# A change to a kernel

A Trainium2 kernel in raw Bass. Each change is traced through the code before it is run; then its result is given, and at the end why.

## The inputs

From the reference program:

~~~python
kernel_name = 'mk_gnn_resnorm_d2_gnn_r32_285f93'
~~~

The reference program's inputs, by name, type and shape:

~~~text
x: float32 [50000, 64]
src: int32 [50000]
dst: int32 [50000]
edge_attr_64: float32 [50000, 64]
L0_gnn_Wq: float32 [3, 64, 64]
L0_gnn_bq: float32 [3, 64]
L0_gnn_Wk: float32 [3, 64, 64]
L0_gnn_bk: float32 [3, 64]
L0_gnn_Wv: float32 [3, 64, 64]
L0_gnn_bv: float32 [3, 64]
L0_gnn_We: float32 [3, 64, 64]
L0_gnn_Ws: float32 [3, 64, 64]
L0_gnn_bs: float32 [3, 64]
L0_gnn_ln_gamma: float32 [2, 64]
L0_gnn_ln_beta: float32 [2, 64]
L1_gnn_Wq: float32 [64, 64]
L1_gnn_Wk: float32 [64, 64]
L1_gnn_Wv: float32 [64, 64]
L1_gnn_Wo: float32 [64, 64]
~~~

## The kernel

This version passes the check below. Parts that the changes do not touch are left out, as marked.

~~~python
from contextlib import ExitStack
import concourse.bass as bass
from concourse import mybir
F32 = mybir.dt.float32
BF16 = mybir.dt.bfloat16
I32 = mybir.dt.int32
ALU = mybir.AluOpType
ACT = mybir.ActivationFunctionType
AX = mybir.AxisListType
P = 128
D = 64
C = 4
MAPC = 14
NODEC = 8
# ... lines 15 to 19 left out
class Half:
    def __init__(self, i, par):
        self.i, self.par = i, par
        self.k = 2 * i + par
    def plus(self, off):
        n = self.par + off
        return Half(self.i + n // 2, n % 2)
    def exists(self, halves):
        return not isinstance(self.k, int) or 0 <= self.k < halves
    def cols(self):
        return bass.ds(self.k * C, C)
class Signal:
    def __init__(self, sem, halves, step=1, layers=LAYERS):
        self.sem, self.halves, self.step, self.layers = sem, halves, step, layers
    def at(self, layer, k, n=None):
        before = self.halves * sum(x < layer for x in self.layers)
        return k * self.step + (before * self.step + (self.step if n is None else n))
class Landing:
    def __init__(self, sems, halves, step=16, layers=LAYERS):
        self.sem, self.halves, self.step, self.layers = sems, halves, step, layers
    def at(self, layer, i):
        before = self.halves // 2 * sum(x < layer for x in self.layers)
# ... lines 42 to 45 left out
def after(eng, signal, layer, h):
    wait(eng, signal.sem, signal.at(layer, h.k))
def landed(eng, landing, layer, h):
    wait(eng, landing.sem[h.par], landing.at(layer, h.i))
def run(eng, halves, step, lo, hi):
    start, stop = 2, (halves - 3) // 2
    for s in range(lo, 2 * start):
        step(Half(s // 2, s % 2))
    with eng.Fori(start, stop) as i:
        step(Half(i, 0))
        step(Half(i, 1))
    for s in range(2 * stop, hi + 1):
        step(Half(s // 2, s % 2))
def stage(fn, h, off, halves):
    h = h.plus(off)
    if h.exists(halves):
        fn(h)
def gnn_kernel(nc, x, src, dst, edge_attr, Wq, bq, Wk, bk, Wv, bv, We, Ws, bs, gamma, beta, Wq1, Wk1, Wv1, Wo1, out):
    N, E = x.shape[0], src.shape[0]
    COLS = -(-E // (P * 2 * C)) * 2 * C
    HALVES = COLS // C
# ... lines 67 to 76 left out
    NH = D // HEADW
# ... lines 78 to 83 left out
    x0_d = nc.dram_tensor("x_at_dst", (EP, D), F32, kind="Internal").ap()
# ... lines 85 to 89 left out
    with ExitStack() as ctx:
        def sb(name, shape, dt=F32):
            return ctx.enter_context(nc.sbuf_tensor(name, shape, dt))
        def sem(name):
            return ctx.enter_context(nc.semaphore(name))
        def signal(name, layers=LAYERS, step=1):
            return Signal(sem(name), HALVES, step, layers)
        def landing(name, layers=LAYERS, step=16):
            return Landing([sem(name + "_a"), sem(name + "_b")], HALVES, step, layers)
        def event(name, layers=LAYERS, step=1):
            return Signal(sem(name), 1, step, layers)
        feats = sb("feats", [P, COLS, D])
# ... lines 102 to 105 left out
        pen = sb("pen", [P, COLS])
        lead = sb("lead", [P, COLS])
        leadend = sb("leadend", [P, COLS])
        ownlast = sb("ownlast", [P, COLS])
        out_i = sb("out_i", [P, COLS], I32)
        M = sb("M", [P, NH, COLS + 1])
        S = sb("S", [P, NH, COLS + 1])
# ... lines 113 to 125 left out
        fix = sb("fix", [P, D])
# ... lines 127 to 133 left out
        xs = sb("xs", [P, 2, C, D])
        fT = sb("fT", [P, 2, C * P])
        xT = sb("xT", [P, 2, 2 * P])
        qs = sb("qs", [P, 2, C, 2 * D])
        alpha = sb("alpha", [P, 2, NH * C])
        dif = sb("dif", [P, 2, 2, NH * C])
        ex = sb("ex", [P, 2, 2, NH * C])
        acc = sb("acc", [P, 2 * C, D])
        cen = sb("cen", [P, 2, C, D])
        var = sb("var", [P, 2, C])
        rstd = sb("rstd", [P, 2, C])
        x0 = sb("x0", [P, 2, C, D])
        yout = sb("yout", [P, 2, C, D])
        oidx = sb("oidx", [P, 2, C], I32)
        leadx = sb("leadx", [P, C, D])
        prod = sb("prod", [P, C, D])
        alphac = sb("alphac", [P, NH * C])
        dif0 = sb("dif0", [P, NH * C])
        pv = sb("pv", [P, C, D])
        carry = sb("carry", [P, D])
        stot = sb("stot", [P, NH * C])
        sinv = sb("sinv", [P, NH * C])
        t1 = sb("t1", [P, C, D])
        t2 = sb("t2", [P, C, D])
        t3 = sb("t3", [P, C, D])
        ez = sb("ez", [P, C, D])
# ... lines 160 to 162 left out
        mean = sb("mean", [P, C])
        hmax = sb("hmax", [P, C])
        esum = sb("esum", [P, C])
        lns = sb("lns", [P, C])
        lnv = sb("lnv", [P, C])
        rmask = sb("rmask", [P, C])
        psT = [ctx.enter_context(nc.psum_tensor(f"psT{i}", [P, 512], F32)) for i in (0, 1)]
        psX = [ctx.enter_context(nc.psum_tensor(f"psX{i}", [P, 512], F32)) for i in (0, 1)]
        psKV = [ctx.enter_context(nc.psum_tensor(f"psKV{i}", [P, 512], F32)) for i in (0, 1)]
        psQ = [ctx.enter_context(nc.psum_tensor(f"psQ{i}", [P, 512], F32)) for i in (0, 1)]
        with ExitStack() as tmp:
            def ts(name, shape, dt=F32):
                return tmp.enter_context(nc.sbuf_tensor(name, shape, dt))
# ... lines 176 to 209 left out
            with nc.Block() as block:
                @block.sync
                def _(sp):
# ... lines 213 to 225 left out
                    for off, tile in ((1, cur), (2, nxt), (0, prv)):
                        sp.dma_start(tile[:, :], dpad[off:off + EP].rearrange("(p j) -> p j", p=P)).then_inc(shifted, 16)
# ... lines 228 to 258 left out
                def _(dve):
# ... lines 260 to 287 left out
                    tt, tsc = nc.vector.tensor_tensor, nc.vector.tensor_scalar
# ... lines 289 to 315 left out
                    nc.vector.tensor_copy(flagrows[:, 2, :], ends[:, 1:2].broadcast_to([P, R])).then_inc(flags_made, 1)
# ... lines 317 to 319 left out
        with ExitStack() as tmp:
            def ts(name, shape, dt=F32):
                return tmp.enter_context(nc.sbuf_tensor(name, shape, dt))
# ... lines 323 to 370 left out
            with nc.Block() as block:
                @block.sync
                def _(sp):
                    W1 = MAPH // 2
                    for phase in (0, 1):
                        def ring(i, par):
                            cols = bass.ds((2 * i + par) * MAPC, MAPC)
                            wait(sp, map_done[par], (i + phase * W1) * (16 * MAPC))
                            if phase == 0:
                                sp.dma_start(mapidx[:, par, :], end_i[:, cols]).then_inc(map_in[par], 16)
                                sp.dma_start(mapval[:, par, :], pos_i[:, cols]).then_inc(map_in[par], 16)
# ... lines 382 to 386 left out
                            sp.dma_start(mapidx[:, par, :], src_i[:, cols]).then_inc(map_in[par], 16)
# ... lines 388 to 480 left out
                def _(dve):
                    LINKS = 14
                    tt, tsc = nc.vector.tensor_tensor, nc.vector.tensor_scalar
                    wide = [P, NODEC, D]
                    def body(i, pars, parts):
# ... lines 486 to 491 left out
                        for t in range(4):
                            for p in pars:
# ... lines 494 to 499 left out
                                if t == 2:
                                    m = nsmall[:, p, 0, :]
                                    link(nc.vector.reduce_max(m, h, AX.X))
                                    tt(h, h, m.unsqueeze(2).broadcast_to(wide), ALU.subtract).then_inc(n_z.sem, 1)
                            if t == 2:
                                for p in pars:
                                    n_ez.wait(dve, i, 0, p)
                                    nc.vector.reduce_sum(nsmall[:, p, 1, :], nb[:, p], AX.X).then_inc(n_es.sem, 1)
                            for p in pars:
# ... lines 509 to 515 left out
                                tt(ncen[:, p], h, nsmall[:, p, 1, :].unsqueeze(2).broadcast_to(wide), ALU.subtract).then_inc(n_cen.sem, 1)
                            for p in pars:
                                n_rstd.wait(dve, i, t, p)
                                wait(dve, nst[t][p], i * 16)
                                tt(nval[:, p, t], ncen[:, p], nrstd[:, p, :].unsqueeze(2).broadcast_to(wide), ALU.mult).then_inc(n_val.sem, 1)
# ... lines 521 to 524 left out
        lead_x, xs_ready = signal("lead_x", (1, 2, 3)), signal("xs_ready", (1, 2, 3))
        gathered, gathered_x = landing("gathered", step=16 * C), landing("gathered_x", (0,), 16 * C)
        edges_in, x0_in = landing("edges_in", (0, 1, 2), 32), landing("x0_in", (2,))
        acc_out, skip_out, rows_out = landing("acc_out"), landing("skip_out", (0, 1, 2)), landing("rows_out", (0, 1, 2))
# ... lines 529 to 531 left out
        prod_done, alpha_done, floor_done = signal("prod_done"), signal("alpha_done"), signal("floor_done", (3,))
        max_done, dif0_done, dif_ready, exp_ready = (signal(s) for s in ("max_done", "dif0_done", "dif_ready", "exp_ready"))
        sum_done, pv_done, seps_done, sinv_done = signal("sum_done"), signal("pv_done"), signal("seps_done"), signal("sinv_done")
        carried, acc_step = signal("carried", (3,), C), signal("acc_step", step=C)
        norm_done, added, relu_done = signal("norm_done"), signal("added"), signal("relu_done", (0, 1, 2))
        agT_made, agT_ready, wo_ready = signal("agT_made", (3,)), signal("agT_ready", (3,)), signal("wo_ready", (3,))
        hmax_done, z_ready, ez_ready, esum_ready = (signal(s, (2,)) for s in ("hmax_done", "z_ready", "ez_ready", "esum_ready"))
        ln_ready, lsm_done, res_done = (signal(s, (2,)) for s in ("ln_ready", "lsm_done", "res_done"))
        res_ready = signal("res_ready", (3,))
        fsum_done, mean_done, cen_ready, rmask_done = (signal(s) for s in ("fsum_done", "mean_done", "cen_ready", "rmask_done"))
        square_done, lnv_done, rstd_ready, value_ready = (signal(s) for s in ("square_done", "lnv_done", "rstd_ready", "value_ready"))
        oidx_ready = signal("oidx_ready", (3,))
        fix_preset, fix_ready, fix_in, fix_out = event("fix_preset"), event("fix_ready"), sem("fix_in"), event("fix_out", step=16)
# ... lines 545 to 554 left out
        cG, cA, cR = sb("cG", [R, P + 1]), sb("cA", [R, P + 1]), sb("cR", [D, P + 1])
        rm, ra, rmF, rf, rt = (sb("r_" + s, [P, R]) for s in ("m", "a", "mF", "f", "t"))
        rx = sb("rx", [P, 2, D])
        fa, fb, fc, fcen = (sb("f_" + s, [P, D]) for s in ("a", "b", "c", "cen"))
        faggT = sb("f_T", [D, P])
        fsm = sb("fsm", [P, 8])
        init = sb("init", [P, D])
        for l in LAYERS:
            H = NH if l == 3 else 1
            F = D // H
            RL = D + H
            SCALE = float(F) ** -0.5
            lag = 3 if l == 3 else 2
            G = 2 * D if l < 3 else D
            def heads(tile, n=C):
                return tile[:, 0:H * n].rearrange("p (h c) -> p h c", h=H)
            def over_features(small):
                return small.rearrange("p h c -> p c h").unsqueeze(3).broadcast_to([P, C, H, F])
            def split(t):
                return t.rearrange("p c (h f) -> p c h f", h=H)
            def wide(small):
                return small.unsqueeze(2).broadcast_to([P, C, D])
            def link_from(eng, semaphore, start):
                n = [start]
# ... lines 579 to 583 left out
            with nc.Block() as block:
                @block.sync
                def _(sp):
                    def load(h):
                        after(sp, transposed, l, h.plus(-2))
                        for lo, hi, t in ((0, SPLIT, edge_attr[0:SPLIT * COLS, :]), (SPLIT, P, etail_d)):
                            e = t.rearrange("(p j) d -> p j d", j=COLS)
                            sp.dma_start(T[lo:hi, h.par, :, 1, :], e[:, h.cols(), :]).then_inc(edges_in.sem[h.par], 16)
                    def load_x0(h):
                        after(sp, res_done, l, h.plus(-2))
                        sp.dma_start(x0[:, h.par, :, :], by_edge(x0_d)[:, h.cols(), :]).then_inc(x0_in.sem[h.par], 16)
                    def keep(h):
                        landed(sp, gathered_x, l, h)
                        sp.dma_start(by_edge(x0_d)[:, h.cols(), :], xs[:, h.par, :, :]).then_inc(x0_out.sem[h.par], 16)
                    def store(h):
                        if l < 3:
                            after(sp, qs_ready, l, h)
                            sp.dma_start(by_edge(skip_d)[:, h.cols(), :], qs[:, h.par, :, D:2 * D]).then_inc(skip_out.sem[h.par], 16)
                        after(sp, acc_step, l, h)
                        sp.dma_start(by_edge(acc_d)[:, h.cols(), :], acc[:, h.par * C:(h.par + 1) * C, :]).then_inc(acc_out.sem[h.par], 16)
                    def store_value(h):
                        after(sp, value_ready, l, h)
                        sp.dma_start(by_edge(rows[l + 1][N:N + EP, :])[:, h.cols(), :], feats[:, h.cols(), :]).then_inc(rows_out.sem[h.par], 16)
                    def step(h):
                        if l < 3:
                            stage(load, h, 2, HALVES)
                        if l == 2:
                            stage(load_x0, h, 0, HALVES)
                        if l == 0:
                            stage(keep, h, 1, HALVES)
                        stage(store, h, -1, HALVES)
                        if l < 3:
                            stage(store_value, h, -2, HALVES)
                    run(sp, HALVES, step, -2, HALVES + 1)
                    for landing_ in (acc_out, skip_out, rows_out, x0_out):
                        if l in landing_.layers:
                            for p in (0, 1):
                                landed(sp, landing_, l, Half(HALVES // 2 - 1, p))
                @block.gpsimd
                def _(pool):
                    bound = pool.to_reg(N - 1 if l == 0 else N + EP - 1)
                    last_node = pool.to_reg(N - 1)
                    last_pos = pool.to_reg(EP - 1)
                    last_row = pool.to_reg(N + EP - 1)
                    def gather_rows(tile, table, index, bnd, semaphore):
                        nc.gpsimd.indirect_dma_start(tile, None, table, bass.IndirectOffsetOnAxis(index, 0),
                                                     bounds_check=bnd, oob_is_err=False).then_inc(semaphore, 16)
                    def scatter_rows(table, index, tile, bnd, semaphore):
                        nc.gpsimd.indirect_dma_start(table, bass.IndirectOffsetOnAxis(index, 0), tile, None,
                                                     bounds_check=bnd, oob_is_err=False).then_inc(semaphore, 16)
                    def gather(h):
                        after(pool, transposed, l, h.plus(-2))
                        after(pool, idx_ready, l, h)
                        if l == 0:
                            landed(pool, x0_out, l, h.plus(-2))
                        pool.sem_inc(pool_step, 1)
                        for c in range(C):
                            gather_rows(T[:, h.par, c, 0, :] if l < 3 else T3[:, h.par, c, :], rows[l], idxr[:, h.par, 0, c:c + 1], bound, gathered.sem[h.par])
                            if l == 0:
                                gather_rows(xs[:, h.par, c, :], rows[0], idxr[:, h.par, 1, c:c + 1], bound, gathered_x.sem[h.par])
                    def scatter(h):
                        after(pool, oidx_ready, l, h)
                        after(pool, value_ready, l, h)
# ... lines 647 to 649 left out
                    def step(h):
                        stage(gather, h, 2, HALVES)
                        if l == 3:
                            stage(scatter, h, -lag, HALVES)
                    run(pool, HALVES, step, -2, HALVES + lag - 1)
                    for p in (0, 1):
                        for landing_ in (acc_out, skip_out, out_done, rows_out):
                            if l in landing_.layers:
                                landed(pool, landing_, l, Half(HALVES // 2 - 1, p))
# ... lines 659 to 666 left out
                    if l < 3:
                        scatter_rows(rows[l + 1], lead_i[:, 1:2], fix[:, :], last_row, fix_out.sem)
                    else:
                        scatter_rows(out, lead_i[:, 2:3], fix[:, :], last_node, fix_out.sem)
                    pool.wait_ge(fix_out.sem, at(fix_out, l))
                @block.tensor
                def _(pe):
                    def transposes(h):
                        p = h.par
                        landed(pe, gathered, l, h)
                        if l < 3:
                            landed(pe, edges_in, l, h)
                        if l == 0:
                            landed(pe, gathered_x, l, h)
                        else:
                            after(pe, xs_ready, l, h)
                        after(pe, fT_ready, l, h.plus(-2))
                        if l < 3:
                            after(pe, xT_ready, l, h.plus(-2))
# ... lines 686 to 691 left out
                        for g in range(2):
                            o = psX[p][:, g * P:(g + 1) * P] if l < 3 else psT[p][:, (2 + g) * P:(3 + g) * P]
                            ins = nc.tensor.transpose(o, xs[:, p, 2 * g:2 * g + 2, :].rearrange("p c d -> p (c d)"), ident[:, :])
                        ins.then_inc(transposed.sem, 1)
                    def products(h):
                        p = h.par
                        after(pe, prod_done, l, h.plus(-2))
                        after(pe, pv_done, l, h.plus(-2))
                        after(pe, fT_ready, l, h)
                        if l < 3:
                            nc.tensor.matmul(psKV[p][:, :], ones3[:, :], bias3[:, l, 0, :, :], start=True, stop=False)
                            for c in range(C):
                                ins = nc.tensor.matmul(psKV[p][:, c * P:(c + 1) * P], fT[:, p, c * P:(c + 1) * P], wkv[:, l, :],
                                                       start=False, stop=(c == C - 1))
                        else:
                            for g in range(2):
                                ins = nc.tensor.matmul(psKV[p][:, g * 2 * P:(g + 1) * 2 * P], fT[:, p, g * P:(g + 1) * P], wkv1[:, :, :],
                                                       start=True, stop=True)
                        ins.then_inc(kv_ready.sem, 1)
                        after(pe, qs_ready, l, h.plus(-2))
                        if l < 3:
                            after(pe, xT_ready, l, h)
                            nc.tensor.matmul(psQ[p][:, :], ones3[:, :], bias3[:, l, 1, :, :], start=True, stop=False)
                        for g in range(2):
                            w = xT[:, p, g * P:(g + 1) * P] if l < 3 else fT[:, p, (2 + g) * P:(3 + g) * P]
                            ins = nc.tensor.matmul(psQ[p][:, g * 2 * G:(g + 1) * 2 * G], w, wqs[:, l, :, :] if l < 3 else wq1[:, :, :],
                                                   start=(l == 3), stop=(l == 3 or g == 1))
                        ins.then_inc(q_ready.sem, 1)
                    def agg_out(h):
                        after(pe, norm_done, l, h)
                        after(pe, agT_ready, l, h.plus(-1))
                        for g in range(2):
                            ins = nc.tensor.transpose(psX[0][:, g * P:(g + 1) * P],
                                                      t1[:, 2 * g:2 * g + 2, :].rearrange("p c d -> p (c d)"), ident[:, :])
                        ins.then_inc(agT_made.sem, 1)
                        after(pe, agT_ready, l, h)
                        after(pe, added, l, h.plus(-1))
                        for g in range(2):
                            ins = nc.tensor.matmul(psX[1][:, g * P:(g + 1) * P], agT[:, g * P:(g + 1) * P], wo1[:, :, :],
# ... lines 731 to 738 stand in the diff
                    pe.wait_ge(ends_ready.sem, at(ends_ready, l))
                    for j, t in enumerate((rm, ra, rmF, rf)):
                        ins = nc.tensor.transpose(psT[0][0:RL, j * P:(j + 1) * P], t[:, 0:RL], ident[:, :])
                    ins.then_inc(ends_T.sem, 1)
                    pe.wait_ge(tot_ready.sem, at(tot_ready, l))
                    nc.tensor.transpose(psT[1][:, 0:RL], ctile["t"][0:RL, :], ident[0:RL, 0:RL]).then_inc(tot_T.sem, 1)
                    if l == 3:
                        pe.wait_ge(f_agg.sem, at(f_agg, l))
                        nc.tensor.transpose(psX[0][0:D, 0:P], fa[:, :], ident[:, :]).then_inc(f_aggT.sem, 1)
                        pe.wait_ge(f_aggTs.sem, at(f_aggTs, l))
                        nc.tensor.matmul(psX[1][:, 0:D], faggT[0:D, :], wo1[0:D, 0, :], start=True, stop=True).then_inc(f_wo.sem, 1)
                    else:
                        pe.wait_ge(fix_ready.sem, at(fix_ready, l))
                        nc.tensor.transpose(psX[0][0:D, 0:P], fix[:, :], ident[:, :]).then_inc(fix_T.sem, 1)
                        pe.wait_ge(init_ready.sem, at(init_ready, l))
                        nc.tensor.transpose(psX[1][:, 0:D], cR[0:D, 1:P + 1], ident[0:D, 0:D]).then_inc(init_T.sem, 1)
                @block.scalar
                def _(act):
                    def evacuate(h):
                        p = h.par
                        after(act, transposed, l, h)
                        after(act, kv_ready, l, h.plus(-2))
                        after(act, q_ready, l, h.plus(-2))
                        nc.scalar.copy(fT[:, p, :], psT[p][:, :]).then_inc(fT_ready.sem, 1)
                        if l < 3:
                            nc.scalar.copy(xT[:, p, :], psX[p][:, 0:2 * P]).then_inc(xT_ready.sem, 1)
                    def indices(h):
                        p = h.par
                        landed(act, gathered, l, h.plus(-2))
                        if l == 0:
                            landed(act, gathered_x, l, h.plus(-2))
                            nc.scalar.copy(idxr[:, p, 1, :], dst_i[:, h.cols()])
                        nc.scalar.copy(idxr[:, p, 0, :], (src_i if l == 0 else row_i)[:, h.cols()]).then_inc(idx_ready.sem, 1)
                    def queries(h):
                        p = h.par
                        after(act, q_ready, l, h)
                        after(act, added if l < 3 else prod_done, l, h.plus(-2))
                        if l < 3:
                            landed(act, skip_out, l, h.plus(-2))
                        nc.scalar.copy(qs[:, p, :, 0:G], psQ[p][:, 0:C * G].rearrange("p (c d) -> p c d", c=C)).then_inc(qs_ready.sem, 1)
                    def residual(h):
                        after(act, xs_ready, l, h)
                        after(act, added, l, h.plus(-2))
                        nc.scalar.copy(x0[:, h.par, :, :], xs[:, h.par, :, :]).then_inc(res_ready.sem, 1)
                    def variance(h):
                        p = h.par
                        after(act, cen_ready, l, h)
                        after(act, value_ready, l, h.plus(-2))
                        for c in range(C):
                            ins = nc.scalar.activation(junk[:, c, :], cen[:, p, c, :], ACT.Square, accum_out=var[:, p, c:c + 1])
# ... lines 789 to 791 left out
                        after(act, lnv_done, l, h)
                        nc.scalar.activation(rstd[:, p, :], lnv[:, :], ACT.Exp, scale=-0.5).then_inc(rstd_ready.sem, 1)
                    def exponentials(h):
                        p = h.par
                        after(act, dif_ready, l, h)
                        after(act, acc_step, l, h.plus(-2))
                        nc.scalar.activation(ex[:, p, :, 0:H * C], dif[:, p, :, 0:H * C], ACT.Exp, scale=SCALE).then_inc(exp_ready.sem, 1)
                    def aggregate(h):
                        after(act, agT_made, l, h)
                        after(act, wo_ready, l, h.plus(-1))
                        nc.scalar.copy(agT[:, :], psX[0][:, 0:2 * P]).then_inc(agT_ready.sem, 1)
                    def log_softmax(h):
                        after(act, z_ready, l, h)
                        nc.scalar.activation(ez[:, :, :], t1[:, :, :], ACT.Exp).then_inc(ez_ready.sem, 1)
# ... lines 806 to 821 stand in the diff
                    act.wait_ge(w_ready.sem, at(w_ready, l))
                    link(nc.scalar.activation(ctile["e1"][0:RL, :], ctile["d1"][0:RL, :], ACT.Exp, scale=SCALE))
                    nc.scalar.activation(ctile["e2"][0:RL, :], ctile["d2"][0:RL, :], ACT.Exp, scale=SCALE).then_inc(w_exp.sem, 1)
                    act.wait_ge(m_ready.sem, at(m_ready, l))
                    link(nc.scalar.activation(ctile["e1"][0:RL, :], ctile["d1"][0:RL, :], ACT.Exp, scale=SCALE))
                    nc.scalar.activation(ctile["e2"][0:RL, :], ctile["d2"][0:RL, :], ACT.Exp, scale=SCALE).then_inc(m_exp.sem, 1)
                    if l == 2:
                        act.wait_ge(f_z.sem, at(f_z, l))
                        nc.scalar.activation(fc[:, :], fa[:, :], ACT.Exp).then_inc(f_ez.sem, 1)
                        act.wait_ge(f_es.sem, at(f_es, l))
                        nc.scalar.activation(fsm[:, 1:2], fsm[:, 0:1], ACT.Ln).then_inc(f_ln.sem, 1)
                    act.wait_ge(f_cen.sem, at(f_cen, l))
                    nc.scalar.activation(fc[:, :], fcen[:, :], ACT.Square, accum_out=fsm[:, 4:5]).then_inc(f_sq.sem, 1)
                    act.wait_ge(f_sq.sem, at(f_sq, l))
                    nc.scalar.activation(fsm[:, 5:6], fsm[:, 4:5], ACT.Ln, bias=eps[:, 0:1], scale=1.0 / D).then_inc(f_lv.sem, 1)
                    act.wait_ge(f_lv.sem, at(f_lv, l))
                    nc.scalar.activation(fsm[:, 6:7], fsm[:, 5:6], ACT.Exp, scale=-0.5).then_inc(f_rstd.sem, 1)
                    chain["act"] = n[0]
# ... lines 840 to 896 stand in the diff
                                                                     ALU.mult, ALU.add)
                            else:
                                tt(carry[:, :].rearrange("p (h f) -> p h f", h=H), before.rearrange("p (h f) -> p h f", h=H),
                                   decay[:, :, c:c + 1].broadcast_to([P, H, F]), ALU.mult).then_inc(carried.sem, 1)
# ... lines 901 to 973 stand in the diff
                    lm = leadend[:, :].unsqueeze(1).broadcast_to([P, H, COLS])
                    link(tt(big[:, 0:H, :], M[:, 0:H, 1:COLS + 1], lm, ALU.mult))
                    link(nc.vector.reduce_sum(fsm[:, 0:H], big[:, 0:H, :], AX.X))
                    hb = [P, H, F]
                    def spread(tile, small):
                        link(nc.vector.tensor_copy(tile[:, 0:D].rearrange("p (h f) -> p h f", h=H), small.unsqueeze(2).broadcast_to(hb)))
                        link(nc.vector.tensor_copy(tile[:, D:RL], small))
                    spread(rmF, fsm[:, 0:H])
                    link(nc.vector.tensor_copy(fsm[:, 4:4 + H], M[:, 0:H, COLS:COLS + 1].rearrange("p h o -> p (h o)")))
                    spread(rm, fsm[:, 4:4 + H])
                    link(tt(big[:, 0:H, :], S[:, 0:H, 1:COLS + 1], lm, ALU.mult))
                    link(nc.vector.memset(rf[:, :], 0.0))
                    link(nc.vector.memset(rx[:, :, :], 0.0))
                    nc.vector.reduce_sum(rf[:, D:RL], big[:, 0:H, :], AX.X).then_inc(fix_preset.sem, 1)
                    dve.wait_ge(fix_preset.sem, at(fix_preset, l))
                    link(nc.vector.tensor_copy(ra[:, 0:D], acc[:, 2 * C - 1, :]))
                    link(nc.vector.tensor_copy(ra[:, D:RL], S[:, 0:H, COLS:COLS + 1].rearrange("p h o -> p (h o)")))
# ... lines 991 to 999 left out
                    link(nc.vector.tensor_tensor_scan(g1, c["wpen"], c["m"], NEVER, ALU.add, ALU.max))
                    link(tt(c["t"], g0, c["wpen"], ALU.add))
                    link(tt(c["d1"], c["t"], g1, ALU.subtract))
                    tt(c["d2"], c["m"], g1, ALU.subtract).then_inc(w_ready.sem, 1)
                    dve.wait_ge(w_exp.sem, at(w_exp, l))
                    link(tt(c["t"], c["e2"], c["a"], ALU.mult))
                    link(nc.vector.tensor_tensor_scan(cA[0:RL, 1:P + 1], c["e1"], c["t"], 0.0, ALU.mult, ALU.add))
                    link(tt(c["a"], g0, c["cpen"], ALU.add))
                    link(tt(c["t"], c["a"], c["mF"], ALU.max))
                    link(tt(c["d1"], c["a"], c["t"], ALU.subtract))
                    tt(c["d2"], c["mF"], c["t"], ALU.subtract).then_inc(m_ready.sem, 1)
                    dve.wait_ge(m_exp.sem, at(m_exp, l))
                    link(tt(c["a"], cA[0:RL, 0:P], c["e1"], ALU.mult))
                    link(tt(c["m"], c["f"], c["e2"], ALU.mult))
                    tt(c["t"], c["a"], c["m"], ALU.add).then_inc(tot_ready.sem, 1)
                    dve.wait_ge(tot_T.sem, at(tot_T, l))
                    link(tsc(fsm[:, 0:H], psT[1][:, D:RL], ends[:, 1:2], 1.0e-9 if l == 3 else None, ALU.add,
# ... lines 1017 to 1023 left out
                    else:
                        nc.vector.tensor_copy(fa[:, :], fb[:, :]).then_inc(f_agg.sem, 1)
                        dve.wait_ge(f_aggT.sem, at(f_aggT, l))
                        nc.vector.tensor_copy(faggT[0:D, :], psX[0][0:D, 0:P]).then_inc(f_aggTs.sem, 1)
                        dve.wait_ge(f_wo.sem, at(f_wo, l))
                        link(tt(fb[:, :], psX[1][:, 0:D], fix[:, :], ALU.add))
                    if l == 2:
                        link(nc.vector.reduce_max(fsm[:, 0:1], fb[:, :], AX.X))
                        tsc(fa[:, :], fb[:, :], fsm[:, 0:1], None, ALU.subtract).then_inc(f_z.sem, 1)
                        dve.wait_ge(f_ez.sem, at(f_ez, l))
                        nc.vector.reduce_sum(fsm[:, 0:1], fc[:, :], AX.X).then_inc(f_es.sem, 1)
# ... lines 1035 to 1039 left out
                    tsc(fcen[:, :], fb[:, :], fsm[:, 3:4], None, ALU.subtract).then_inc(f_cen.sem, 1)
                    dve.wait_ge(f_rstd.sem, at(f_rstd, l))
                    tsc(fix[:, :], fcen[:, :], fsm[:, 6:7], ends[:, 0:1], ALU.mult, ALU.mult).then_inc(fix_ready.sem, 1)
                    if l < 3:
# ... lines 1044 to 1046 left out
                        nc.vector.tensor_tensor_scan(cR[:, 0:P][:, ::-1], ctile["noend"][0:D, ::-1], ctile["a"][0:D, ::-1], 0.0,
                                                     ALU.mult, ALU.add).then_inc(init_ready.sem, 1)
# ... lines 1049 to 1073 left out
~~~

## The check

Each version is built for the chip and then run in the instruction-level simulator with its race detector on. The run must end, and the outputs must be finite and agree with the reference within bounds. A version can fail by a data race, a semaphore race, a deadlock, NaN or inf, wrong values, a read of memory that it has not written, or a refusal by the build. The simulator fills memory that was never written with NaN and refuses most reads of bytes that still belong to an earlier tile.

## Change 1, to the kernel above

~~~diff
--- before.py
+++ after.py
@@ -731,8 +731,8 @@
                                                    start=True, stop=True)
                         ins.then_inc(wo_ready.sem, 1)
                     def step(h):
+                        stage(products, h, 0, HALVES)
                         stage(transposes, h, 1, HALVES)
-                        stage(products, h, 0, HALVES)
                         if l == 3:
                             stage(agg_out, h, -1, HALVES)
                     run(pe, HALVES, step, -1, HALVES)
@@ -806,16 +806,17 @@
                         after(act, esum_ready, l, h)
                         nc.scalar.activation(lns[:, :], esum[:, :], ACT.Ln).then_inc(ln_ready.sem, 1)
                     def step(h):
+                        stage(queries, h, 0, HALVES)
                         stage(evacuate, h, 1, HALVES)
                         stage(indices, h, 3, HALVES)
-                        stage(queries, h, 0, HALVES)
-                        stage(variance, h, -lag, HALVES)
-                        stage(exponentials, h, 0, HALVES)
                         if l == 2:
                             stage(log_softmax, h, -1, HALVES)
                         if l == 3:
+                            stage(aggregate, h, -1, HALVES)
+                        stage(variance, h, -lag, HALVES)
+                        stage(exponentials, h, 0, HALVES)
+                        if l == 3:
                             stage(residual, h, 0, HALVES)
-                            stage(aggregate, h, -1, HALVES)
                     act.preload_act_table_set("natural_log_exp_and_others")
                     run(act, HALVES, step, -3, HALVES + lag - 1)
                     link, n = link_from(act, s_link, chain.get("act", 0))
@@ -840,57 +841,65 @@
                 @block.vector
                 def _(dve):
                     tt, tsc = nc.vector.tensor_tensor, nc.vector.tensor_scalar
+                    def kv_of(h):
+                        return psKV[h.par][:, :].rearrange("p (c d) -> p c d", c=C)
+                    def lead_part(h):
+                        after(dve, xs_ready, l, h.plus(-1))
+                        tt(leadx[:, :, :], wide(lead[:, h.cols()]), fix[:, :].unsqueeze(1).broadcast_to([P, C, D]), ALU.mult).then_inc(lead_x.sem, 1)
                     def inputs(h):
-                        p = h.par
-                        after(dve, xs_ready, l, h.plus(-1))
                         after(dve, transposed, l, h.plus(-2))
                         if l == 3:
                             after(dve, res_ready, l, h.plus(-2))
-                        tt(leadx[:, :, :], wide(lead[:, h.cols()]), fix[:, :].unsqueeze(1).broadcast_to([P, C, D]), ALU.mult).then_inc(lead_x.sem, 1)
                         after(dve, lead_x, l, h)
-                        tt(xs[:, p, :, :], leadx[:, :, :], feats[:, h.cols(), :], ALU.add).then_inc(xs_ready.sem, 1)
-                    def scores(h):
-                        p, j = h.par, h.k * C
-                        kv = psKV[p][:, :].rearrange("p (c d) -> p c d", c=C)
+                        tt(xs[:, h.par, :, :], leadx[:, :, :], feats[:, h.cols(), :], ALU.add).then_inc(xs_ready.sem, 1)
+                    def qk_product(h):
                         after(dve, kv_ready, l, h)
                         after(dve, qs_ready, l, h)
-                        tt(prod[:, :, :], kv[:, :, 0:D], qs[:, p, :, 0:D], ALU.mult).then_inc(prod_done.sem, 1)
-                        a = heads(alpha[:, p, :])
+                        tt(prod[:, :, :], kv_of(h)[:, :, 0:D], qs[:, h.par, :, 0:D], ALU.mult).then_inc(prod_done.sem, 1)
+                    def scores(h):
                         after(dve, prod_done, l, h)
-                        nc.vector.reduce_sum(a.rearrange("p h c -> p c h"), split(prod[:, :, :]), AX.X).then_inc(alpha_done.sem, 1)
+                        nc.vector.reduce_sum(heads(alpha[:, h.par, :]).rearrange("p h c -> p c h"), split(prod[:, :, :]), AX.X).then_inc(alpha_done.sem, 1)
+                    def maxima(h):
+                        j, am = h.k * C, heads(alpha[:, h.par, :])
                         after(dve, alpha_done, l, h)
-                        am = a
                         if l == 3:
                             am = heads(alphac[:, :])
-                            tsc(am, a, -1.0e9 / SCALE, None, ALU.max).then_inc(floor_done.sem, 1)
+                            tsc(am, heads(alpha[:, h.par, :]), -1.0e9 / SCALE, None, ALU.max).then_inc(floor_done.sem, 1)
                             after(dve, floor_done, l, h)
                         for hd in range(H):
                             ins = nc.vector.tensor_tensor_scan(M[:, hd, bass.ds(j + 1, C)], pen[:, h.cols()], am[:, hd, :],
                                                                M[:, hd, bass.ds(j, 1)], ALU.add, ALU.max)
                         ins.then_inc(max_done.sem, 1)
+                    def decays(h):
                         after(dve, max_done, l, h)
                         after(dve, dif_ready, l, h.plus(-1))
-                        tt(heads(dif0[:, :]), M[:, 0:H, bass.ds(j, C)], pen[:, h.cols()].unsqueeze(1).broadcast_to([P, H, C]),
+                        tt(heads(dif0[:, :]), M[:, 0:H, bass.ds(h.k * C, C)], pen[:, h.cols()].unsqueeze(1).broadcast_to([P, H, C]),
                            ALU.add).then_inc(dif0_done.sem, 1)
+                    def exponents(h):
+                        p, m = h.par, M[:, 0:H, bass.ds(h.k * C + 1, C)]
                         after(dve, exp_ready, l, h.plus(-2))
                         after(dve, dif0_done, l, h)
-                        tt(heads(dif[:, p, 0, :]), heads(dif0[:, :]), M[:, 0:H, bass.ds(j + 1, C)], ALU.subtract)
-                        tt(heads(dif[:, p, 1, :]), a, M[:, 0:H, bass.ds(j + 1, C)], ALU.subtract).then_inc(dif_ready.sem, 1)
-                    def sums(h):
+                        tt(heads(dif[:, p, 0, :]), heads(dif0[:, :]), m, ALU.subtract)
+                        tt(heads(dif[:, p, 1, :]), heads(alpha[:, p, :]), m, ALU.subtract).then_inc(dif_ready.sem, 1)
+                    def totals(h):
                         p, j = h.par, h.k * C
                         decay, weight = heads(ex[:, p, 0, :]), heads(ex[:, p, 1, :])
-                        v = psKV[p][:, :].rearrange("p (c d) -> p c d", c=C)[:, :, D:2 * D]
                         after(dve, exp_ready, l, h)
                         for hd in range(H):
                             ins = nc.vector.tensor_tensor_scan(S[:, hd, bass.ds(j + 1, C)], decay[:, hd, :], weight[:, hd, :],
                                                                S[:, hd, bass.ds(j, 1)], ALU.mult, ALU.add)
                         ins.then_inc(sum_done.sem, 1)
+                    def weighted(h):
+                        after(dve, exp_ready, l, h)
                         after(dve, acc_step, l, h.plus(-1))
-                        tt(split(pv[:, :, :]), split(v), over_features(weight), ALU.mult).then_inc(pv_done.sem, 1)
-                        after(dve, pv_done, l, h)
-                        landed(dve, acc_out, l, h.plus(-2))
-                        for c in range(C):
+                        tt(split(pv[:, :, :]), split(kv_of(h)[:, :, D:2 * D]), over_features(heads(ex[:, h.par, 1, :])), ALU.mult).then_inc(pv_done.sem, 1)
+                    def accumulate(c):
+                        def piece(h):
+                            p, decay = h.par, heads(ex[:, h.par, 0, :])
                             before = acc[:, (p * C + c - 1) % (2 * C), :]
+                            if c == 0:
+                                after(dve, pv_done, l, h)
+                                landed(dve, acc_out, l, h.plus(-2))
                             wait(dve, acc_step.sem, acc_step.at(l, h.k, c))
                             if l < 3:
                                 ins = nc.vector.scalar_tensor_tensor(acc[:, p * C + c, :], before, decay[:, 0, c:c + 1], pv[:, c, :],
@@ -901,73 +910,86 @@
                                 wait(dve, carried.sem, carried.at(l, h.k, c + 1))
                                 ins = tt(acc[:, p * C + c, :], carry[:, :], pv[:, c, :], ALU.add)
                             ins.then_inc(acc_step.sem, 1)
+                        return piece
+                    acc0, acc1, acc2, acc3 = (accumulate(c) for c in range(C))
+                    def divisors(h):
                         after(dve, sum_done, l, h)
+                        after(dve, sinv_done, l, h.plus(-1))
+                        tsc(heads(stot[:, :]), S[:, 0:H, bass.ds(h.k * C + 1, C)], 1.0e-9 if l == 3 else 0.0, None, ALU.add).then_inc(seps_done.sem, 1)
+                    def inverses(h):
                         after(dve, norm_done, l, h.plus(-1))
-                        total = S[:, 0:H, bass.ds(j + 1, C)]
-                        tsc(heads(stot[:, :]), total, 1.0e-9 if l == 3 else 0.0, None, ALU.add).then_inc(seps_done.sem, 1)
                         after(dve, seps_done, l, h)
                         nc.vector.reciprocal(heads(sinv[:, :]), heads(stot[:, :])).then_inc(sinv_done.sem, 1)
+                    def aggregates(h):
+                        p = h.par
                         after(dve, sinv_done, l, h)
                         after(dve, acc_step, l, h)
                         if l == 3:
                             after(dve, agT_made, l, h.plus(-1))
                         tt(split(t1[:, :, :]), split(acc[:, p * C:(p + 1) * C, :]), over_features(heads(sinv[:, :])), ALU.mult).then_inc(norm_done.sem, 1)
-                        if l < 3:
-                            finish(h)
-                    def finish(h):
-                        p = h.par
+                    def skip_added(h):
                         if l < 3:
                             after(dve, norm_done, l, h)
-                            tt(t2[:, :, :], t1[:, :, :], qs[:, p, :, D:2 * D], ALU.add).then_inc(added.sem, 1)
-                            after(dve, added, l, h)
-                            tsc(t3[:, :, :], t2[:, :, :], 0.0, None, ALU.max).then_inc(relu_done.sem, 1)
-                            after(dve, relu_done, l, h)
+                            tt(t2[:, :, :], t1[:, :, :], qs[:, h.par, :, D:2 * D], ALU.add).then_inc(added.sem, 1)
                         else:
                             after(dve, wo_ready, l, h)
                             after(dve, res_ready, l, h)
-                            tt(t3[:, :, :], psX[1][:, 0:C * D].rearrange("p (c d) -> p c d", c=C), x0[:, p, :, :], ALU.add).then_inc(added.sem, 1)
-                            after(dve, added, l, h)
-                        if l == 2:
-                            nc.vector.reduce_max(hmax[:, :], t3[:, :, :], AX.X).then_inc(hmax_done.sem, 1)
-                            after(dve, hmax_done, l, h)
-                            tt(t1[:, :, :], t3[:, :, :], wide(hmax[:, :]), ALU.subtract).then_inc(z_ready.sem, 1)
-                            after(dve, ez_ready, l, h)
-                            nc.vector.reduce_sum(esum[:, :], ez[:, :, :], AX.X).then_inc(esum_ready.sem, 1)
-                            after(dve, ln_ready, l, h)
-                            tt(t2[:, :, :], t1[:, :, :], wide(lns[:, :]), ALU.subtract).then_inc(lsm_done.sem, 1)
-                            after(dve, lsm_done, l, h)
-                            landed(dve, x0_in, l, h)
-                            tt(t3[:, :, :], t2[:, :, :], x0[:, p, :, :], ALU.add).then_inc(res_done.sem, 1)
-                            after(dve, res_done, l, h)
+                            tt(t3[:, :, :], psX[1][:, 0:C * D].rearrange("p (c d) -> p c d", c=C), x0[:, h.par, :, :], ALU.add).then_inc(added.sem, 1)
+                    def relu(h):
+                        after(dve, added, l, h)
+                        tsc(t3[:, :, :], t2[:, :, :], 0.0, None, ALU.max).then_inc(relu_done.sem, 1)
+                    def shifted_max(h):
+                        after(dve, relu_done, l, h)
+                        nc.vector.reduce_max(hmax[:, :], t3[:, :, :], AX.X).then_inc(hmax_done.sem, 1)
+                        after(dve, hmax_done, l, h)
+                        tt(t1[:, :, :], t3[:, :, :], wide(hmax[:, :]), ALU.subtract).then_inc(z_ready.sem, 1)
+                    def exp_sum(h):
+                        after(dve, ez_ready, l, h)
+                        nc.vector.reduce_sum(esum[:, :], ez[:, :, :], AX.X).then_inc(esum_ready.sem, 1)
+                    def log_added(h):
+                        after(dve, ln_ready, l, h)
+                        tt(t2[:, :, :], t1[:, :, :], wide(lns[:, :]), ALU.subtract).then_inc(lsm_done.sem, 1)
+                        after(dve, lsm_done, l, h)
+                        landed(dve, x0_in, l, h)
+                        tt(t3[:, :, :], t2[:, :, :], x0[:, h.par, :, :], ALU.add).then_inc(res_done.sem, 1)
+                    def row_sums(h):
+                        after(dve, (relu_done, relu_done, res_done, added)[l], l, h)
                         nc.vector.reduce_sum(csum[:, :], t3[:, :, :], AX.X).then_inc(fsum_done.sem, 1)
+                    def means(h):
                         after(dve, fsum_done, l, h)
                         tsc(mean[:, :], csum[:, :], 1.0 / D, None, ALU.mult).then_inc(mean_done.sem, 1)
+                    def centred(h):
                         after(dve, mean_done, l, h)
                         after(dve, value_ready, l, h.plus(-2))
-                        tt(cen[:, p, :, :], t3[:, :, :], wide(mean[:, :]), ALU.subtract).then_inc(cen_ready.sem, 1)
+                        tt(cen[:, h.par, :, :], t3[:, :, :], wide(mean[:, :]), ALU.subtract).then_inc(cen_ready.sem, 1)
+                    def row_scales(h):
+                        after(dve, rstd_ready, l, h)
+                        after(dve, value_ready, l, h.plus(-1))
+                        tt(rmask[:, :], rstd[:, h.par, :], ownlast[:, h.cols()], ALU.mult).then_inc(rmask_done.sem, 1)
                     def values(h):
                         p = h.par
-                        after(dve, rstd_ready, l, h)
-                        after(dve, value_ready, l, h.plus(-1))
-                        tt(rmask[:, :], rstd[:, p, :], ownlast[:, h.cols()], ALU.mult).then_inc(rmask_done.sem, 1)
                         after(dve, rmask_done, l, h)
                         if l == 3:
                             landed(dve, out_done, l, h.plus(-2))
                             nc.vector.tensor_copy(oidx[:, p, :], out_i[:, h.cols()]).then_inc(oidx_ready.sem, 1)
                         target = feats[:, h.cols(), :] if l < 3 else yout[:, p, :, :]
                         tt(target, cen[:, p, :, :], wide(rmask[:, :]), ALU.mult).then_inc(value_ready.sem, 1)
+                    f, v = (-1, -2) if l < 3 else (-2, -3)
+                    pieces = [(weighted, -1), (qk_product, 0), (totals, -1), (acc0, -1), (scores, 0), (acc1, -1), (maxima, 0),
+                              (acc2, -1), (decays, 0), (acc3, -1), (exponents, 0), (divisors, -1), (row_scales, v), (inverses, -1),
+                              (values, v)]
+                    if l == 3:
+                        pieces += [(skip_added, f), (aggregates, -1), (row_sums, f), (lead_part, 2), (means, f), (inputs, 2), (centred, f)]
+                    elif l == 2:
+                        pieces += [(aggregates, -1), (lead_part, 2), (skip_added, f), (relu, f), (shifted_max, f), (inputs, 2),
+                                   (exp_sum, f), (log_added, f), (row_sums, f), (means, f), (centred, f)]
+                    else:
+                        pieces += [(aggregates, -1)] + [(lead_part, 2)] * (l > 0) + [(skip_added, f)] + [(inputs, 2)] * (l > 0)
+                        pieces += [(relu, f), (row_sums, f), (means, f), (centred, f)]
                     def step(h):
-                        if l > 0:
-                            stage(inputs, h, 1, HALVES)
-                        stage(scores, h, 0, HALVES)
-                        if l == 3:
-                            stage(sums, h, -1, HALVES)
-                            stage(finish, h, -2, HALVES)
-                            stage(values, h, -3, HALVES)
-                        else:
-                            stage(values, h, -2, HALVES)
-                            stage(sums, h, -1, HALVES)
-                    run(dve, HALVES, step, -1, HALVES + lag - 1)
+                        for piece, off in pieces:
+                            stage(piece, h, off, HALVES)
+                    run(dve, HALVES, step, -2, HALVES + lag - 1)
                     link, n = link_from(dve, c_link, chain.get("dve", 0))
                     after(dve, value_ready, l, Half(HALVES // 2 - 1, 1))
                     after(dve, max_done, l, Half(HALVES // 2 - 1, 1))
~~~

### Trace

1. The diff, hunk by hunk.
- PE `step`: `products(h)` now precedes `transposes(h+1)`. Touches `psKV`, `psQ`, `psT`, `psX`, `kv_ready`, `q_ready`, `transposed`.
- ACT `step`: `queries` moves first; `log_softmax(-1)` (l == 2) and `aggregate(-1)` (l == 3) now come before `variance(-lag)` and `exponentials(0)`; `residual` comes last.
- DVE first part: `inputs` is split into `lead_part` and `inputs`, both at offset 2 instead of 1. `scores` is split into `qk_product`, `scores`, `maxima`, `decays`, `exponents`. `sums` becomes `totals`, `weighted`, `acc0..acc3`. Same buffers and semaphores.
- DVE second part: `divisors`, `inverses`, `aggregates`, and the finish and values pieces; `divisors` gains a wait on `sinv_done(h-1)`. A list `pieces` sets the order; `run` starts at -2.

2. PE order. Can `products(s)` be first? It waits on `prod_done(s-2)` and `pv_done(s-2)`, both issued by DVE step s-1, and on `fT_ready(s)`, from `evacuate(s)` in ACT step s-1, which needs `transposes(s)` of PE step s-1. All lie one step back. `transposes(s+1)` needs `xs_ready(s+1)`, now issued at DVE step s-1 by offset 2. The order closes. Writing `psKV[p]` at half s waits for both DVE readers of half s-2, and `psQ[p]` waits for `qs_ready(s-2)`, so the banks stay guarded.

3. ACT `queries(s)` first: it waits on `q_ready(s)` (PE step s, first item) and, for l < 3, on `added(s-2)`, from `skip_added(s-2)` in DVE step s-1. For l == 3 it waits on `prod_done(s-2)`, also DVE step s-1. `skip_out(s-2)` comes from SP step s-1, after `acc_step(s-3)`. Closed.

4. Single buffers on DVE. The Trainium skill states for VectorE that a same-engine read after write needs a wait despite the DRAIN, so each RAW must have one, and reuse is checked too.
- `prod`: written by `qk_product(s)`; its reader `scores(s-1)` is covered by the `alpha_done` wait in `maxima(s-1)`. RAW by `prod_done`.
- `alpha[p]`: the last reader `exponents(s-2)` is covered by `decays(s-1)` waiting on `dif_ready(s-2)`.
- `dif0`: `decays(s)` waits on `dif_ready(s-1)`. `dif[p]`: `exponents` waits on `exp_ready(s-2)`.
- `pv`: `weighted(s-1)` waits on `acc_step(s-2)`; `acc0` waits on `pv_done`.
- `stot`: the new `sinv_done(h-1)` wait. `sinv`: `inverses` waits on `norm_done(h-1)`.
- `S`: the scan of half s-1 reads the last column of half s-2, whose `sum_done` was met in `divisors(s-2)`.

5. `acc` ring of eight slots, C = 4. Half 0 uses slots 0..3, half 1 uses 4..7, half 2 uses 0..3 again. For half 1, c = 0, `before` is slot 3, and `wait(... acc_step.at(l, 1, 0))` gives 4 plus the base, so slot 3 is complete. Half 2 overwrites slot 0 at step 3; `aggregates(0)` read it at step 1, and `inverses(1)` at step 2 waited on `norm_done(0)`. `acc_out(0)` is also waited on. The closure binds c through the argument of `accumulate`. No fault.

6. `t1`, `t2`, `t3`, `mean`. For l < 3, `relu(s-1)` rewrites `t3`, which `centred(s-2)` read; `row_scales(s-2)` earlier in the step waits on `rstd_ready(s-2)`, produced by ACT after `cen_ready(s-2)`. In layers 0 and 1 `t1` is rewritten by `aggregates(s-1)` after `relu(s-2)` met `added(s-2)`; in layer 2 `exp_sum(s-2)` and `log_added(s-2)` have also met `ez_ready(s-2)` and `lsm_done(s-2)`, and at l == 3 `aggregates(s-1)` waits on `agT_made(s-2)`. The same `rstd_ready` wait protects `t3` and `mean` at l == 3. The reuse is ordered, but it makes `row_scales` a real dependence on ACT, early in the DVE step.

7. Does ACT reach `variance` in time in layers 0 and 1? `row_scales(s-2)` in DVE step s waits on `rstd_ready(s-2)`, from `variance(s-2)` in ACT step s. Ahead of it stand `queries(s)`, `evacuate(s+1)`, `indices(s+3)`. Of these, `queries(s)` needs products of PE step s, `evacuate(s+1)` needs `transposed(s+1)`, and `indices(s+3)` needs `gathered(s+1)`. None needs a DVE piece after `row_scales` in step s. `variance(s-2)` needs `cen_ready(s-2)` from DVE step s-1. These layers progress.

8. Same question for l == 2, where `lag = 2`, `f, v = (-1, -2)`. Take step 2. DVE passes `exponents(1+1)` and `divisors(1)`, then meets `row_scales(0)`: `after(dve, rstd_ready, l, h)`, value 2*HALVES + 1. That increment is the end of `variance(0)`, which is `stage(variance, h, -lag, HALVES)` in ACT step 2. Immediately ahead of it in ACT step 2 is `stage(log_softmax, h, -1, HALVES)`, thus `log_softmax(1)`: `after(act, z_ready, l, h)` with value 2.
   Who gives the second `z_ready`? Only `shifted_max(1)`, at offset f = -1, which is DVE step 2, well behind `(row_scales, v)` in the list. `shifted_max(0)` in step 1 gives only 1. So DVE waits for ACT's `variance(0)`, and ACT waits for DVE's `shifted_max(1)`. The skill describes ScalarE and VectorE queues as strict FIFO, so neither piece can pass the other.

9. Could an earlier increment meet either wait? `z_ready` is `signal(s, (2,))`, so its base is 0 and no earlier layer feeds it. `rstd_ready` covers all layers, but `before` counts 2*HALVES from layers 0 and 1, exactly consumed. Neither is met early. In the old order `variance(-lag)` stood ahead of `log_softmax`, which kept the cycle open. The left-out lines 789 to 791 are inside `variance` and cannot move it ahead of `log_softmax`.

10. l == 3 for completeness: DVE step 3 meets `row_scales(0)` waiting on `variance(0)` in ACT step 3; ahead of that is `aggregate(2)`, which waits on `agT_made(2)`, from PE `agg_out(2)`, which waits on `norm_done(2)`, from `aggregates(2)` later in DVE step 3. This is a second cycle of the same shape, never reached.

11. Weighing. Buffer reuse and banks close under printed waits, and no allocation changes. The cycle of step 8 is independent of timing and arises in layer 2 at the first step where `row_scales` exists. The forecast is a deadlock between the vector and scalar engines.

Verdict before the run: it deadlocks (chance of passing: 3 in 100).

### Result

The version deadlocked.

~~~text
DeadlockException: Deadlock detected!
simulate(): machine quiescent with 7 timeline(s) still parked — deadlock:
  Core 0: DVE waits for ACT, ACT waits for DVE.
  The program has branches, so an instruction said to be still to come may never run.
  Core 0: DVE is stuck at I-5976 (EventSemaphore, just before kernel.py:968): rstd_ready (Sem202) is 196 and must be >= 197. ACT I-5537 (Activation, kernel.py:793) would add 1, but comes 8 instructions after I-5525, where ACT is stuck; 19 more instructions would add to it.
  Core 0: ACT is stuck at I-5525 (Activation, kernel.py:805): z_ready (Sem189) is 1 and must be >= 2. DVE I-5995 (TensorTensor, kernel.py:945) would add 1, but comes 11 instructions after I-5976, where DVE is stuck; 8 more instructions would add to it.
  Core 0: PE is stuck at I-5271 (EventSemaphore, just before kernel.py:687): xs_ready (Sem143) is 102 and must be >= 103. DVE I-5998 (TensorTensor, kernel.py:854) would add 1, but comes 13 instructions after I-5976, where DVE is stuck; 15 more instructions would add to it.
  Core 0: PL is stuck at I-9126 (FusedRegOps, just before kernel.py:629): transposed (Sem163) is 200 and must be >= 201. PE I-5277 (Matmult, kernel.py:694) would add 1, but comes 6 instructions after I-5271, where PE is stuck; 15 more instructions would add to it.
  Core 0: SP is stuck at I-4882 (DMACopy, kernel.py:606): value_ready (Sem203) is 196 and must be >= 197. DVE I-5982 (TensorTensor, kernel.py:976) would add 1, but comes 4 instructions after I-5976, where DVE is stuck; 19 more instructions would add to it.
~~~

## Trying a fix

Step 8 found this fault: DVE needs rstd_ready 197, behind `log_softmax(1)`; ACT needs z_ready 2, behind `row_scales(0)`. Moving `variance` before `log_softmax` cuts it. The same move cuts step 10's cycle at `aggregate`, and leaves the new DVE order intact.

~~~diff
--- before.py
+++ after.py
@@ -810,9 +810,9 @@
                         stage(evacuate, h, 1, HALVES)
                         stage(indices, h, 3, HALVES)
+                        stage(variance, h, -lag, HALVES)
                         if l == 2:
                             stage(log_softmax, h, -1, HALVES)
                         if l == 3:
                             stage(aggregate, h, -1, HALVES)
-                        stage(variance, h, -lag, HALVES)
                         stage(exponentials, h, 0, HALVES)
                         if l == 3:
~~~

`variance` now needs only `cen_ready` from the previous DVE step, so `row_scales` can pass and DVE reaches `shifted_max` and `aggregates`. In layer 3 `residual(s)` stays behind `aggregate(s-1)`, whose `norm_done` comes before `inputs(s+2)`, so that order also closes. No count or space total changes. The remaining risk is a race in layers 2 and 3, which the deadlock hid; the printed reuse waits cover `t1`, `t2`, `t3` and `x0`. Chance of passing: 90 in 100.

The patched version passed the check.

The run confirms that the order closes in every layer; it was not run on a chip. The patch cures the fault and gives up one part of the change: `log_softmax` and `aggregate` ahead of `variance`. No run tested the layer 3 part of the move alone. The forecast's "needs only `cen_ready`" is false: `variance` also waits with `after(act, value_ready, l, h.plus(-2))`, and on `lnv_done`. That `value_ready` comes from the DVE step two back, so the order still closes. Lines 789 to 791, inside `variance`, are left out; that nothing in them reopens the cycle rests on the run.

## Why change 1 failed

The deciding rule is in the code and the message: each engine's awaited increment stands behind the other engine's own wait. Before the change ACT issued `variance` ahead of `log_softmax`, and DVE ran layer 2's `values` before `sums`, so the pair closed. The Trainium skill's statement that ScalarE and VectorE queues are strict FIFO, with its account of unsatisfiable waits as hangs, means that a chip would hang too (not run).

The trace in hindsight. The forecast was right, and step 8 decided it, with the right pair, half numbers and wait values.

Step 3 is false in "For l == 3 it waits on `prod_done(s-2)`, also DVE step s-1": `qk_product` has offset 0, so that increment is in DVE step s-2. Step 2's "All lie one step back" is false for the same `prod_done(s-2)`, two steps back. Neither alters the finding.

The result confirms step 9: no earlier increment met either wait. Step 10's layer 3 cycle was not run; by the code it is real, and the patched version lacks it, since ACT there issues `variance(s-3)` before `aggregate(s-1)`.

To carry over. When stages of a software pipeline are reordered on two in-order engines, write out one step of both lists by half number and check that no wait on one engine stands before the increment that the other engine needs to reach the awaited one. Follow chains through a third engine as well, as in step 10's cycle through PE. Do it per layer, since the offsets differ.
